# Attention output: transposes of the attended rows move from `acc` to the score banks, with the first tile turned in two parts and later tiles turned two ahead

A Trainium2 kernel in raw Bass, reviewed for correctness before it was run.

## The reference

~~~python
import numpy as np
import jax
import jax.numpy as jnp
def _softmax(x, axis=-1):
    return jax.nn.softmax(x, axis=axis)
def _gelu(x):
    return jax.nn.gelu(x, approximate=True)
def _silu(x):
    return jax.nn.silu(x)
def _sigmoid(x):
    return jax.nn.sigmoid(x)
def _layernorm(x, axis=-1, eps=1e-05):
    m = jnp.mean(x, axis=axis, keepdims=True)
    v = jnp.var(x, axis=axis, keepdims=True)
    return (x - m) / jnp.sqrt(v + eps)
def _scatter_add(tgt, idx, src, axis=0):
    return tgt.at[idx].add(src)
def _segment_sum(src, seg, n):
    return jax.ops.segment_sum(src, seg, n)
kernel_name = 'mk_xattn_ffn_d1_seqx_r4_77a25b'
def setup_inputs(seed: int=0):
    np.random.seed(seed)
    _w = jnp.asarray
    def _rec_inputs():
        import jax
        import jax.numpy as jnp
        _rk = jax.random.key(seed)
        x = 0.002226 + 0.9996 * jax.random.normal(jax.random.fold_in(_rk, 1), (4, 1024, 256), jnp.float32)
        _lenS = 1024 - jax.random.randint(jax.random.fold_in(_rk, 7), (4,), 0, max(1, 1024 // 4) + 1, jnp.int32)
        _lenS2 = 154 - jax.random.randint(jax.random.fold_in(_rk, 8), (4,), 0, max(1, 154 // 4) + 1, jnp.int32)
        _ctx_1024P = jax.random.normal(jax.random.fold_in(_rk, 11), (4, 16, 256), jnp.float32)
        _ctx_1024c = jax.random.dirichlet(jax.random.fold_in(_rk, 511), 0.3 * jnp.ones((16,), jnp.float32), (4, 154))
        _ctx_1024t = jnp.einsum('bsk,bkd->bsd', _ctx_1024c, _ctx_1024P)
        _ctx_1024t = _ctx_1024t * jax.lax.rsqrt(jnp.mean(jnp.square(_ctx_1024t)) + 1e-12) * 0.953939
        ctx_1024 = -0.000125008 + 0.999885 * (_ctx_1024t + 0.3 * jax.random.normal(jax.random.fold_in(_rk, 611), (4, 154, 256), jnp.float32))
        return (x, ctx_1024)
    x, ctx_1024 = _rec_inputs()
    def _L0_xattn_setup():
        import jax, jax.numpy as jnp
        import numpy as np
        EPS = 1e-05
        def layer_norm(x, g, b):
            mu = jnp.mean(x, axis=-1, keepdims=True)
            var = jnp.var(x, axis=-1, keepdims=True)
            return (x - mu) * jax.lax.rsqrt(var + EPS) * g + b
        key = jax.random.key(seed)
        ks = jax.random.split(key, 8)
        dim, heads, dim_head = (256, 16, 64)
        inner = heads * dim_head
        b, n, m = (8, 1024, 64)
        s = dim ** (-0.5)
        return {'x': jax.random.normal(ks[0], (b, n, dim), jnp.float32), 'latents': jax.random.normal(ks[1], (b, m, dim), jnp.float32), 'ln_m_g': jnp.ones((dim,), jnp.float32), 'ln_m_b': jnp.zeros((dim,), jnp.float32), 'ln_l_g': jnp.ones((dim,), jnp.float32), 'ln_l_b': jnp.zeros((dim,), jnp.float32), 'Wq': jax.random.normal(ks[2], (dim, inner), jnp.float32) * s, 'Wkv': jax.random.normal(ks[3], (dim, 2 * inner), jnp.float32) * s, 'Wout': jax.random.normal(ks[4], (inner, dim), jnp.float32) * s}
    _L0_xattn_all = _L0_xattn_setup()
    _L0_xattn_in = {k: v for k, v in _L0_xattn_all.items() if k in ('ln_m_g', 'ln_m_b', 'ln_l_g', 'ln_l_b', 'Wq', 'Wkv', 'Wout')}
    del _L0_xattn_all
    def _L0_ffn_setup():
        import jax, jax.numpy as jnp
        import numpy as np
        D_MODEL = 256
        D_HIDDEN = 1024
        NUM_EXPERTS = 8
        B, T = (2, 512)
        key = jax.random.key(seed)
        ks = jax.random.split(key, 8)
        s = 0.02
        x = jax.random.normal(ks[0], (B, T, D_MODEL), dtype=jnp.float32)
        Wg = jax.random.normal(ks[1], (D_MODEL, NUM_EXPERTS), dtype=jnp.float32) * s
        bg = jnp.zeros((NUM_EXPERTS,), dtype=jnp.float32)
        W1 = jax.random.normal(ks[2], (NUM_EXPERTS, D_MODEL, D_HIDDEN), dtype=jnp.float32) * s
        b1 = jnp.zeros((NUM_EXPERTS, D_HIDDEN), dtype=jnp.float32)
        W2 = jax.random.normal(ks[3], (NUM_EXPERTS, D_HIDDEN, D_MODEL), dtype=jnp.float32) * s
        b2 = jnp.zeros((NUM_EXPERTS, D_MODEL), dtype=jnp.float32)
        return {'x': x, 'Wg': Wg, 'bg': bg, 'W1': W1, 'b1': b1, 'W2': W2, 'b2': b2}
    _L0_ffn_all = _L0_ffn_setup()
    _L0_ffn_in = {k: v for k, v in _L0_ffn_all.items() if k in ('Wg', 'bg', 'W1', 'b1', 'W2', 'b2')}
    del _L0_ffn_all
    return {'x': x, 'ctx_1024': ctx_1024, 'L0_xattn_ln_m_g': _L0_xattn_in['ln_m_g'], 'L0_xattn_ln_m_b': _L0_xattn_in['ln_m_b'], 'L0_xattn_ln_l_g': _L0_xattn_in['ln_l_g'], 'L0_xattn_ln_l_b': _L0_xattn_in['ln_l_b'], 'L0_xattn_Wq': _L0_xattn_in['Wq'], 'L0_xattn_Wkv': _L0_xattn_in['Wkv'], 'L0_xattn_Wout': _L0_xattn_in['Wout'], 'L0_ffn_Wg': _L0_ffn_in['Wg'], 'L0_ffn_bg': _L0_ffn_in['bg'], 'L0_ffn_W1': _L0_ffn_in['W1'], 'L0_ffn_b1': _L0_ffn_in['b1'], 'L0_ffn_W2': _L0_ffn_in['W2'], 'L0_ffn_b2': _L0_ffn_in['b2']}
def reference(x, ctx_1024, L0_xattn_ln_m_g, L0_xattn_ln_m_b, L0_xattn_ln_l_g, L0_xattn_ln_l_b, L0_xattn_Wq, L0_xattn_Wkv, L0_xattn_Wout, L0_ffn_Wg, L0_ffn_bg, L0_ffn_W1, L0_ffn_b1, L0_ffn_W2, L0_ffn_b2):
    import jax
    import jax.numpy as jnp
    def _L0_xattn_ref(x, latents, ln_m_g, ln_m_b, ln_l_g, ln_l_b, Wq, Wkv, Wout):
        import jax, jax.numpy as jnp
        import numpy as np
        EPS = 1e-05
        def layer_norm(x, g, b):
            mu = jnp.mean(x, axis=-1, keepdims=True)
            var = jnp.var(x, axis=-1, keepdims=True)
            return (x - mu) * jax.lax.rsqrt(var + EPS) * g + b
        heads, dim_head = (16, 64)
        scale = dim_head ** (-0.5)
        x = layer_norm(x, ln_m_g, ln_m_b)
        lat = layer_norm(latents, ln_l_g, ln_l_b)
        b, m, _ = lat.shape
        q = lat @ Wq
        kv_input = jnp.concatenate([x, lat], axis=1)
        kv = kv_input @ Wkv
        k, v = jnp.split(kv, 2, axis=-1)
        def split_heads(t):
            return t.reshape(t.shape[0], t.shape[1], heads, dim_head).transpose(0, 2, 1, 3)
        q, k, v = (split_heads(q), split_heads(k), split_heads(v))
        dots = jnp.einsum('bhid,bhjd->bhij', q, k) * scale
        attn = jax.nn.softmax(dots, axis=-1)
        out = jnp.einsum('bhij,bhjd->bhid', attn, v)
        out = out.transpose(0, 2, 1, 3).reshape(b, m, heads * dim_head)
        return out @ Wout
    def _L0_ffn_ref(x, Wg, bg, W1, b1, W2, b2):
        import jax, jax.numpy as jnp
        import numpy as np
        D_MODEL = 256
        D_HIDDEN = 1024
        NUM_EXPERTS = 8
        B, T = (2, 512)
        gate_logits = jnp.einsum('btd,de->bte', x, Wg) + bg
        gate_scores = jax.nn.softmax(gate_logits, axis=-1)
        top1_idx = jnp.argmax(gate_scores, axis=-1)
        top1_mask = jax.nn.one_hot(top1_idx, NUM_EXPERTS, dtype=x.dtype)
        top1_weight = jnp.sum(gate_scores * top1_mask, axis=-1, keepdims=True)
        h = jax.nn.silu(jnp.einsum('btd,edh->bteh', x, W1) + b1)
        o = jnp.einsum('bteh,ehd->bted', h, W2) + b2
        y = jnp.sum(o * top1_mask[..., None], axis=2) * top1_weight
        return y
    x = x + _L0_xattn_ref(ctx_1024, _layernorm(x, axis=-1), L0_xattn_ln_m_g, L0_xattn_ln_m_b, L0_xattn_ln_l_g, L0_xattn_ln_l_b, L0_xattn_Wq, L0_xattn_Wkv, L0_xattn_Wout)
    x = x + _L0_ffn_ref(_layernorm(x, axis=-1), L0_ffn_Wg, L0_ffn_bg, L0_ffn_W1, L0_ffn_b1, L0_ffn_W2, L0_ffn_b2)
    return x
_drawn_inputs = setup_inputs
def setup_inputs(seed=0):
    import zlib
    import numpy as np
    out = dict(_drawn_inputs(seed))
    spreads = {'L0_xattn_ln_m_g': (1.0, 0.2),
     'L0_xattn_ln_m_b': (0.0, 0.289),
     'L0_xattn_ln_l_g': (1.0, 0.2),
     'L0_xattn_ln_l_b': (0.0, 0.1),
     'L0_ffn_bg': (0.0, 0.527),
     'L0_ffn_b1': (0.0, 0.8),
     'L0_ffn_b2': (0.0, 0.413)}
    factors = {'L0_ffn_W1': 2.823, 'L0_ffn_W2': 2.667}
    for name, (base, spread) in spreads.items():
        noise = np.random.default_rng([zlib.crc32(name.encode()), seed]).standard_normal(out[name].shape)
        drawn = base * np.exp(spread * noise) if base else spread * noise
        out[name] = jnp.asarray(drawn.astype(out[name].dtype))
    for name, factor in factors.items():
        out[name] = (out[name] * factor).astype(out[name].dtype)
    return out
~~~

## The kernel before

This version passed the check below.

Parts that the change does not touch are left out, as marked.

~~~python
import concourse.bass as bass
from concourse import mybir
from contextlib import ExitStack
F32 = mybir.dt.float32
F16 = mybir.dt.float16
I32 = mybir.dt.int32
ALU = mybir.AluOpType
ACT = mybir.ActivationFunctionType
AX = mybir.AxisListType
ds = bass.ds
P = 128
B, N, D = 4, 1024, 256
C = 154
H, DH = 16, 64
INNER = H * DH
E, F = 8, 1024
KD = D // P
NT = N // P
KEYS = N + C
JT = 10
TAIL = C - P
PAIRS = H // 2
CT = B * C
CTILES = -(-CT // P)
TOK = B * N
TT = TOK // P
EPS = 1e-5
SCALE = float(DH) ** -0.5
HALF = 512
SORTED = TT + E - 1
NOBODY = 2 * TOK
STATS = 6
MEAN, VARIANCE, INVERSE, WEIGHT, STAT = 0, 1, 2, 3, 4
ROW = D + STAT
MIDDLE = TOK // 2
COPY = 32
COPIES = 3
WIDE = N + P + COPIES * COPY
CW = 2 * P
def key_rows(j):
    return COPIES * COPY if j == JT - 1 else P
HEADS = B * H
MAX_TAILS = [(0, 1, 2), (3, 4, 5), (6, 7)]
VALUE_TILES = [(0, 1, 2), (3, 4, 5), (6, 7), (8, 9)]
QK = 3
AHEAD = 3
PROBS = 4
SPLITS = 4
SETS = 3
VROW = 2 * DH + 2
MAIN_PARTS = 6
LOW_PARTS = 3
LOW_ON_VECTOR = (JT - 1,)
LOW_ON_POOL = [j for j in range(JT) if j not in LOW_ON_VECTOR]
MAXIMA = [(t, c) for t in range(NT) for c in range(2)]
STEPS = [
# ... lines 57 to 67 left out
FIRST = sum(step.count("first") for step in STEPS)
# ... lines 69 to 76 left out
GATED_FROM = 4
TURN_PLACE, GATE_PLACE = (6, 3), (9, 3)
RSTD_STEP, NORM_STEP = 3, 4
CHOICE_PARTS = 9
POWERS_TILE, WEIGHED_TILE = 1, 5
# ... lines 82 to 84 left out
WEIGHTS = 2 * E
PIECES = HEADS // WEIGHTS
PIECE = D * F // P // PIECES
PIECE_STEPS = (2, 5)
def is_wanted(chunk):
    return chunk[1] < (HEADS // 2 if chunk[0] == "v" else HEADS)
def chunks_beside(h):
# ... lines 92 to 98 left out
    return made
def outputs_behind(h):
    return h // H if h % H == H - 1 else None
BEFORE = [("qk", 0, c) for c in range(QK)] + [("v", 0, g) for g in range(len(VALUE_TILES))] + \
    [("qk", 1, c) for c in range(QK)] + maxima(0, MAXIMA) + [("tail", 0, i) for i in range(len(MAX_TAILS))] + \
    maxima(1, MAXIMA[:2]) + [("turn", 0)] + maxima(1, MAXIMA[2:FIRST])
BESIDE = [chunks_beside(h) for h in range(HEADS)]
# ... lines 106 to 122 left out
NUMBER = {chunk: n for n, chunk in enumerate(in_order())}
# ... lines 124 to 133 left out
class Gate:
    def __init__(self, nc, stack, Wg, bg):
        def sb(name, shape, dt=F32):
            return stack.enter_context(nc.sbuf_tensor(name, shape, dt))
        def sem(name):
            return stack.enter_context(nc.semaphore(name))
# ... lines 140 to 169 left out
        self.steps = Steps(self.step, 0)
    def power(self, act, b):
        act.wait_ge(self.shifted_ready, b + 1)
        self.nc.scalar.activation(self.powers[:, :, :], self.shifted[:, :, :], ACT.Exp).then_inc(self.powers_ready, 1)
    def choose(self, dve, b, part):
        vector = self.nc.vector
        ts = slice(b * NT, b * NT + NT)
# ... lines 177 to 188 left out
        if part == 0:
            link(vector.tensor_reduce(self.top[:, :], logits, AX.X, ALU.max))
            vector.tensor_tensor(out=self.shifted[:, :, :], in0=logits, in1=per_token(self.top[:, :]),
                                 op=ALU.subtract).then_inc(self.shifted_ready, 1)
        elif part == 1:
            link(vector.tensor_tensor(out=self.marks[:, :, :], in0=logits, in1=per_token(self.top[:, :]),
# ... lines 195 to 220 left out
def attention(nc, x, ctx_in, ln, Wq, Wkv, Wout, x2_dram, gate, W1, W2, split_dram):
# ... lines 222 to 229 left out
    with stack:
        def sb(name, shape, dt):
            return stack.enter_context(nc.sbuf_tensor(name, shape, dt))
        def pb(name, shape, dt):
            return stack.enter_context(nc.psum_tensor(name, shape, dt))
        def sem(name):
            return stack.enter_context(nc.semaphore(name))
# ... lines 237 to 328 left out
        def group_of(group):
            if group == 0:
                return 4, context_parts, [sum(h) for h in C_HALVES]
            first = (group - 1) * N
            return 0, lambda w, i, cols: [(slice(0, cols), zx[w][:, :, first + i * HALF:first + i * HALF + cols])], \
                [HALF, HALF]
        def context_parts(w, i, cols):
            parts, at = [], i * HALF
            while at < i * HALF + cols:
                b, c = at // C, at % C
                n = min(C - c, i * HALF + cols - at)
                parts.append((slice(at - i * HALF, at - i * HALF + n), zc[w][:, :, b * CW + c:b * CW + c + n]))
                at += n
            return parts
        SUMS = NT // 2 * (DH + 1)
        sums_in_acc = acc[:, :].rearrange("p (i c) -> p i c", i=2)[:, :, 0:SUMS]
        C_ROWS = [min(P, CT - t * P) for t in range(CTILES)]
        C_HALVES = [C_ROWS[0:4], C_ROWS[4:]]
        X_HALVES = [[P] * 4, [P] * 4]
        def at_least(eng, s, value):
            if value > 0:
                eng.wait_ge(s, value)
        def bank_of(chunk):
            return aux[NUMBER[chunk] % 2]
        def copies(keys):
            return keys[:, N + P:WIDE].rearrange("p (m c) -> p m c", c=COPY)[:, :, 0:TAIL]
        def tail_of(keys):
            return keys[DH:P, N + P:KEYS].unsqueeze(1).to_broadcast([DH, COPIES - 1, TAIL])
        def value_bank(bank, g):
            return bank[:, 0:len(VALUE_TILES[g]) * P].rearrange("p (j c d) -> p j c d", c=2, d=DH)
        def value_half(pair, g, half):
            a, b = VALUE_TILES[g][0], VALUE_TILES[g][-1] + 1
            first = half * (DH + 2)
            return values[pair % 2][:, :, a:b, first:first + DH].rearrange("p c j d -> p j c d")
        def chunk_cols(c):
            return c * HALF, min(c * HALF + HALF, KEYS)
        def whole_program(head, put_out):
            for h in range(HEADS):
                head(h)
                if outputs_behind(h) is not None:
                    put_out(outputs_behind(h))
        def tile_ahead(h, j):
            return (h + 1, j + AHEAD - JT) if j + AHEAD >= JT else (h, j + AHEAD)
        def wait_high(eng, h, j):
            eng.wait_ge(high_done, JT * h + j + 1)
        def wait_low(eng, h, j):
            if j in LOW_ON_VECTOR:
                eng.wait_ge(low_on_vector, len(LOW_ON_VECTOR) * h + LOW_ON_VECTOR.index(j) + 1)
            else:
                eng.wait_ge(low_on_pool, len(LOW_ON_POOL) * h + LOW_ON_POOL.index(j) + 1)
        def prob(h, j):
            return probs[(JT * h + j) % PROBS]
        def halves(h, j):
            return [split[(JT * h + j) % SPLITS] for split in probs_split]
        block = stack.enter_context(nc.Block())
        @block.sync
        def _(sp):
            for i, v in enumerate(ln):
                sp.dma_start(ln_rows[2 * i:2 * i + 2, :], v.rearrange("(k p) -> k p", p=P)).then_inc(ln_loaded, 16)
            full = CTILES - 1
            sp.dma_start(x_stage[0][:, 0:full, :], ctx_rows[0:full * P, :].rearrange("(t p) d -> p t d", p=P))\
                .then_inc(x_loaded[0], 16)
            sp.dma_start(x_stage[0][0:C_ROWS[full], full, :], ctx_rows[full * P:CT, :]).then_inc(x_loaded[0], 16)
            for i in range(2):
                sp.dma_start(w_stage[i].rearrange("p (k n) -> p k n", k=KD), weights[i]).then_inc(w_loaded[i], 16)
            for b in range(B):
# ... lines 395 to 405 left out
            def load_piece(n):
                at_least(sp, piece_low, n)
                weight, part = n // PIECES, n % PIECES
                rows = (W1, W2)[weight % 2][weight // 2].rearrange("(k p) n -> p k n", p=P)
                if weight % 2:
                    ks = rows.shape[1] // PIECES
                    src = rows[:, part * ks:part * ks + ks, :]
                else:
# ... lines 414 to 485 left out
        def _(pool):
# ... lines 487 to 511 left out
            for i in range(2):
                pool.wait_ge(w_high, i + 1)
                nc.gpsimd.tensor_tensor(out=wqk[1][:, :, :, i, :].rearrange("p k h d -> p (k h) d"),
                                        in0=w_stage[i].rearrange("p (k d) -> p k d", d=DH),
                                        in1=wqk[0][:, :, :, i, :].rearrange("p k h d -> p (k h) d"),
                                        op=ALU.subtract).then_inc(w_low, 1)
            for i, w in enumerate((wv, wo)):
                pool.wait_ge(w_high, i + 3)
# ... lines 520 to 531 left out
            for h in range(HEADS):
                for j in range(JT):
# ... lines 534 to 538 left out
                    elif j == PIECE_STEPS[1]:
                        pool.wait_ge(piece_high, h + 1)
                        nc.gpsimd.tensor_tensor(out=piece_out[1][:, :], in0=piece_in[:, :], in1=piece_out[0][:, :],
                                                op=ALU.subtract).then_inc(piece_low, 1)
        @block.scalar
        def _(act):
            for i in range(2):
                act.wait_ge(w_loaded[i], 16)
                nc.scalar.activation(wqk[0][:, :, :, i, :].rearrange("p k h d -> p (k h) d"),
                                     w_stage[i].rearrange("p (k d) -> p k d", d=DH), ACT.Copy).then_inc(w_high, 1)
            def late_weight(i):
                w = (wv, wo)[i]
                act.wait_ge(w_loaded[i], 32)
                nc.scalar.activation(w[0][:, :, :].rearrange("p k n -> p (k n)"), w_stage[i], ACT.Copy)\
                    .then_inc(w_high, 1)
            def root(group):
                act.wait_ge(var_ready, group + 1)
                if group == 0:
                    nc.scalar.activation(std[:, 0:CTILES], mean_var[:, 0:CTILES, 1], ACT.Sqrt, bias=eps_col[:, :])\
# ... lines 558 to 561 left out
            def affine(group):
                param, dst, halves = group_of(group)
                for i, cols in enumerate(halves):
                    act.wait_ge(z_turned, 2 * group + i + 1)
                    if group >= 1:
                        act.wait_ge(z_low, 2 * group - 1 + i)
                    for k in range(KD):
                        last = nc.scalar.activation(probs[i][:, k * HALF:k * HALF + cols],
# ... lines 570 to 572 left out
                    last.then_inc(z_affine, 1)
                    act.wait_ge(z_affine, 2 * group + i + 1)
                    src = probs[i][:, :].rearrange("p (k c) -> p k c", k=KD)
                    for part, to in dst(0, i, cols):
                        last = nc.scalar.activation(to, src[:, :, part], ACT.Copy)
                    last.then_inc(z_high, 1)
            act.wait_ge(ones_ready, 1)
            root(0)
            act.wait_ge(ln_ready, 1)
            for group in range(B + 1):
                if group < B:
# ... lines 584 to 587 left out
            def exponent(h, j):
                act.wait_ge(score_full, JT * h + j + 1)
                before = JT * h + j - PROBS
                if before >= 0:
                    wait_low(act, before // JT, before % JT)
                act.sem_inc(act_turns, 1)
                r = key_rows(j)
                nc.scalar.activation(prob(h, j)[0:r, :], score[j % 2][0:r, :], ACT.Exp, scale=SCALE)\
                    .then_inc(exp_done, 1)
            def high_half(h, j):
                r = key_rows(j)
                at_least(act, av_done, 2 * (JT * h + j - SPLITS + 1))
                nc.scalar.activation(halves(h, j)[0][0:r, :], score[j % 2][0:r, :], ACT.Exp, scale=SCALE)\
                    .then_inc(high_done, 1)
            def head(h):
                for j in range(JT):
                    of, jj = tile_ahead(h, j)
                    if of < HEADS:
                        exponent(of, jj)
                        high_half(of, jj)
            def deviation(b, t):
                n = b * NT + t
                act.wait_ge(x2_aggregated, n + 1)
                nc.scalar.activation(x2_std[:, n:n + 1], gate.stat[:, n, VARIANCE:VARIANCE + 1], ACT.Sqrt, bias=eps_col[:, :])\
                    .then_inc(x2_std_ready, 1)
            def put_out(b):
                for t in range(NT + 2):
                    if t < NT:
                        act.wait_ge(att_turned, b * NT + t + 1)
                        act.sem_inc(act_turns, 1)
                        nc.scalar.activation(att_cols[0][t % 2][:, :, :].rearrange("p k t -> p (k t)"), acc[:, :],
                                             ACT.Copy).then_inc(att_high, 1)
                    if t == POWERS_TILE and b >= 1:
                        gate.power(act, b - 1)
                    if t >= 2:
                        deviation(b, t - 2)
            for j in range(AHEAD):
                exponent(0, j)
                high_half(0, j)
            whole_program(head, put_out)
        @block.vector
        def _(dve):
            for i in range(2):
                nc.vector.memset(k_low[i][:, N + P:WIDE], 0.0)
                nc.vector.memset(k_low[i][DH:DH + 1, 0:N + P], 1.0)
                for k in range(KD):
                    nc.vector.memset(zc[i][:, k, :].rearrange("p (b c) -> p b c", c=CW)[:, :, C:CW], 0.0)
            for i in range(SETS):
                nc.vector.memset(k_high[i][:, N + P:WIDE], 0.0)
            nc.vector.memset(neg_max[:, :], 0.0)
            for i in range(2):
                nc.vector.memset(values[i][:, :, 0:JT - 1, DH:DH + 2], 1.0)
                nc.vector.memset(values[i][:, :, JT - 1, DH:DH + 2], 0.0)
            nc.vector.memset(eps_square[:, :], EPS * EPS)
            nc.vector.memset(eps_col[:, :], EPS).then_inc(ones_ready, 1)
            nc.vector.memset(mean_var[:, :, :], 1.0).then_inc(z_step, 1)
            dve.wait_ge(z_step, 1)
            for i in range(2):
                nc.vector.memset(copies(k_low[i])[DH:DH + 1], 1.0)
                for copy in (0, 2):
                    last = nc.vector.memset(values[i][copy * COPY:copy * COPY + TAIL, :, JT - 1, DH:DH + 1], 1.0)
            last.then_inc(ones_ready, 1)
            dve.wait_ge(ln_turned, 1)
# ... lines 651 to 653 left out
            def normalise(group):
                rows, tiles = (x_stage[0], C_ROWS) if group == 0 else (x_stage[group % 2], [P] * NT)
                for t, r in enumerate(tiles):
                    last = nc.vector.bn_stats(stats[0:r, t, :], rows[0:r, t, :])
                steps.mark(last)
# ... lines 659 to 679 left out
            for b in range(B):
                dve.wait_ge(x_loaded[(b + 1) % 2], 16 * (b // 2 + 1) + (32 if b % 2 else 0))
                normalise(b + 1)
                split(b)
# ... lines 684 to 692 left out
            def consume(chunk):
                kind, g = chunk[0], chunk[1]
                bank, number = bank_of(chunk), NUMBER[chunk]
                if kind == "qk":
                    lo, hi = chunk_cols(chunk[2])
                    dve.wait_ge(aux_full, number + 1)
                    if chunk[2] == 0:
                        at_least(dve, arranged, MAIN_PARTS * 16 * g)
                        at_least(dve, low_arranged, LOW_PARTS * 16 * g)
                    nc.vector.tensor_copy(raw[0][:, lo:hi], bank[:, 0:hi - lo]).then_inc(raw_high, 1)
                    dve.wait_ge(raw_high, QK * g + chunk[2] + 1)
                    nc.vector.tensor_tensor(out=raw[1][:, lo:hi], in0=bank[:, 0:hi - lo], in1=raw[0][:, lo:hi],
                                            op=ALU.subtract).then_inc(aux_done, 1)
                elif kind == "v":
                    dve.wait_ge(aux_full, number + 1)
                    if chunk[2] == 0:
                        at_least(dve, av_done, 2 * JT * 2 * (g - 1))
                    nc.vector.tensor_copy(value_half(g, chunk[2], 0), value_bank(bank, chunk[2])).then_inc(values_high, 1)
                    dve.wait_ge(values_high, len(VALUE_TILES) * g + chunk[2] + 1)
                    high, low = [value_half(g, chunk[2], half) for half in range(2)]
                    made = value_bank(bank, chunk[2])
                    if chunk[2] == len(VALUE_TILES) - 1:
                        second = high[COPY:2 * COPY, 1]
                        nc.vector.tensor_tensor(out=second, in0=made[COPY:2 * COPY, 1], in1=second, op=ALU.subtract)
                        high, low, made = [a[:, 0:1] for a in (high, low, made)]
                    nc.vector.tensor_tensor(out=low, in0=made, in1=high, op=ALU.subtract).then_inc(aux_done, 1)
                elif kind == "max":
                    _, _, t, c = chunk
# ... lines 721 to 733 left out
                elif kind == "turn":
                    dve.wait_ge(aux_full, number + 1)
                    at_least(dve, max_sent, 16 * (g - 1))
                    nc.vector.tensor_copy(max_row[g % 2][:, :], bank[0:NT, 0:P]).then_inc(aux_done, 1)
                elif kind == "xt":
                    dve.wait_ge(aux_full, number + 1)
# ... lines 740 to 760 left out
            def normalise_rows(b, t):
                n = b * NT + t
                dve.wait_ge(x2_rstd_ready, n + 1)
                nc.vector.tensor_scalar(g_rows[t % 2][:, :], x2_keep[:, t, :], gate.stat[:, n, MEAN:MEAN + 1],
                                        gate.stat[:, n, INVERSE:INVERSE + 1], ALU.subtract, ALU.mult).then_inc(g_rows_ready, 1)
            def take_rows(h):
                for i in range(2):
                    dve.wait_ge(av_done, 2 * (JT * h + JT - 1) + i + 1)
                    sums = sums_in_acc[:, i, :].rearrange("p (t c) -> p t c", c=DH + 1)
                    ts = slice(i * (NT // 2), (i + 1) * (NT // 2))
                    nc.vector.reciprocal(recip[:, ts], sums[:, :, DH]).then_inc(recip_done, 1)
                    dve.wait_ge(recip_done, 2 * h + i + 1)
                    nc.vector.tensor_tensor(out=att_rows[:, ts, h % H, :], in0=sums[:, :, 0:DH],
                                            in1=recip[:, ts].unsqueeze(2).to_broadcast([P, NT // 2, DH]), op=ALU.mult)\
                        .then_inc(rows_taken, 1)
            def split_tile(h, j):
                if j in LOW_ON_VECTOR:
                    rows = slice(2 * COPY, 3 * COPY)
                    high = halves(h, j)[0][rows, :]
                    wait_high(dve, h, j)
                    nc.vector.tensor_tensor(out=high, in0=prob(h, j)[rows, :], in1=high,
                                            op=ALU.subtract).then_inc(low_on_vector, 1)
            def head(h):
                for j in range(JT):
                    for chunk in BESIDE[h][j]:
                        if chunk:
                            consume(chunk)
                    of, jj = tile_ahead(h, j)
                    if of < HEADS:
                        split_tile(of, jj)
                    if gated_beside(h):
                        b, t = gated_beside(h)
                        if t == 0 and j == RSTD_STEP:
                            inverse(b, range(NT))
                        if j == NORM_STEP:
                            normalise_rows(b, t)
                take_rows(h)
            def put_out(b):
                steps = output_chunks(b)
                for t in range(len(steps) + 1):
                    if t < NT:
                        dve.wait_ge(att_high, b * NT + t + 1)
                        nc.vector.tensor_tensor(out=att_cols[1][t % 2][:, :, :].rearrange("p k t -> p (k t)"),
                                                in0=acc[:, :],
                                                in1=att_cols[0][t % 2][:, :, :].rearrange("p k t -> p (k t)"),
                                                op=ALU.subtract).then_inc(att_low, 1)
                    if t >= 1:
                        for chunk in steps[t - 1]:
                            consume(chunk)
                    if b >= 1 and t < CHOICE_PARTS:
                        gate.choose(dve, b - 1, t)
                    if b == B - 1 and 0 <= t - 2 < NT:
                        inverse(b, [t - 2])
                        normalise_rows(b, t - 2)
            dve.wait_ge(gate_loaded, 32)
            dve.wait_ge(gate.consts, 11)
            for chunk in BEFORE:
                consume(chunk)
            for j in range(AHEAD):
                split_tile(0, j)
            whole_program(head, put_out)
        @block.tensor
        def _(pe):
            pe.wait_ge(ident_ready, 2)
            pe.wait_ge(ln_loaded, 64)
            nc.tensor.transpose(aux[0][:, 0:8], ln_rows[:, :], ident[0:8, 0:8]).then_inc(ln_turned, 1)
            def turn(rows, group, halves):
                pe.wait_ge(z_ready, group + 1)
                t = 0
                for i, half in enumerate(halves):
                    if group >= 1:
                        pe.wait_ge(z_affine, 2 * group + i - 1)
                    for q, r in enumerate(half):
                        for k in range(KD):
                            lo = k * HALF + q * P
                            last = nc.tensor.transpose(score[i][:, lo:lo + r], rows[0:r, t, k * P:k * P + P],
                                                       ident[0:r, 0:r])
                        t += 1
# ... lines 839 to 845 left out
            pe.wait_ge(gate_loaded, 32)
            def summed(out, pairs):
                for i, (a, b) in enumerate(pairs):
                    last = nc.tensor.matmul(out, a, b, start=(i == 0), stop=(i == len(pairs) - 1))
                return last
            def produce(chunk):
                bank, number = bank_of(chunk), NUMBER[chunk]
                at_least(pe, aux_done, number - 1)
                kind, g = chunk[0], chunk[1]
                if kind == "qk":
                    batch = g // H
                    lo, hi = chunk_cols(chunk[2])
                    pairs = []
                    for k in range(KD):
                        rhs = [z[:, k, batch * CW:batch * CW + C] for z in zc] if lo >= N else \
                            [z[:, k, batch * N + lo:batch * N + hi] for z in zx]
                        lhs = [m[:, k, g % H, :, :].rearrange("p c d -> p (c d)") for m in wqk]
                        pairs += [(lhs[0], rhs[0]), (lhs[0], rhs[1]), (lhs[1], rhs[0])]
                    last = summed(bank[:, 0:hi - lo], pairs)
                elif kind == "max":
                    _, _, t, c = chunk
                    if t == 0 and c == 0:
                        pe.wait_ge(arranged, MAIN_PARTS * 16 * (g + 1))
                    last = summed(bank[:, :], [(q_both[g % SETS][:, t * P:t * P + P],
                                                k_high[g % SETS][:, c * HALF:c * HALF + HALF])])
                elif kind == "tail":
                    for i, t in enumerate(MAX_TAILS[chunk[2]]):
                        last = summed(bank[:, i * C:i * C + C], [(q_both[g % SETS][:, t * P:t * P + P],
                                                                  k_high[g % SETS][:, N:KEYS])])
                elif kind == "xt":
                    pe.wait_ge(g_rows_ready, g * NT + chunk[2] + 1)
                    for k in range(KD):
                        last = nc.tensor.transpose(bank[:, k * P:k * P + P], g_rows[chunk[2] % 2][:, k * P:k * P + P],
                                                   ident[:, :])
                elif kind == "gate":
                    pe.wait_ge(aux_done, NUMBER["xt", g, chunk[2]] + 1)
                    last = summed(bank[:, 0:E], [(g_cols[chunk[2] % 2][:, k, :], gate.wg[:, k, :]) for k in range(KD)])
                elif kind == "out":
                    t = chunk[2]
                    pe.wait_ge(att_low, g * NT + t + 1)
                    pairs = []
                    for k in range(INNER // P):
                        lhs = [a[t % 2][:, k, :] for a in att_cols]
                        rhs = [w[:, k, :] for w in wo]
                        pairs += [(lhs[0], rhs[0]), (lhs[0], rhs[1]), (lhs[1], rhs[0])]
                    last = summed(bank[:, 0:D], pairs)
                elif kind == "turn":
                    pe.wait_ge(max_ready, g + 1)
                    last = nc.tensor.transpose(bank[:, 0:P], neg_max[:, :], ident[:, :])
                else:
                    batch, pair = g // PAIRS, g % PAIRS
                    for i, j in enumerate(VALUE_TILES[chunk[2]]):
                        pairs = []
                        for k in range(KD):
                            lhs = [z[:, k, batch * N + j * P:batch * N + j * P + P] for z in zx] if j < NT else \
                                [z[:, k, batch * CW + (j - NT) * P:batch * CW + (j - NT) * P + P] for z in zc]
                            rhs = [m[:, k, pair * P:pair * P + P] for m in wv]
                            pairs += [(lhs[0], rhs[0]), (lhs[0], rhs[1]), (lhs[1], rhs[0])]
                        last = summed(bank[:, i * P:i * P + P], pairs)
                last.then_inc(aux_full, 1)
            def scores(h, j, i):
                if i == 0:
                    at_least(pe, exp_done, JT * h + j - 1)
                    if JT * h + j >= 2:
                        wait_high(pe, (JT * h + j - 2) // JT, (j - 2) % JT)
                    if j == 0:
                        pe.wait_ge(low_arranged, LOW_PARTS * 16 * (h + 1))
                        pe.wait_ge(max_sent, 16 * (h + 1))
                r = key_rows(j)
                cols = slice(i * HALF, i * HALF + HALF)
                keys = slice(j * P, j * P + r)
                last = summed(score[j % 2][0:r, cols], [(k_high[h % SETS][:, keys], q_both[h % SETS][:, cols]),
                                                        (k_low[h % 2][:, keys], q_max[h % 2][:, cols])])
                if i == 1:
                    last.then_inc(score_full, 1)
            def weigh(h, j, i):
                if i == 0:
                    wait_low(pe, h, j)
                if j == 0:
                    at_least(pe, rows_taken, 2 * (h - 1) + i + 1)
                    if i == 0:
                        pe.wait_ge(aux_done, NUMBER["v", h // 2, len(VALUE_TILES) - 1] + 1)
                r = key_rows(j)
                value = values[h // 2 % 2][0:r, h % 2, j, :]
                copied = j == JT - 1
                for q in range(NT // 2):
                    out = sums_in_acc[:, i, q * (DH + 1):(q + 1) * (DH + 1)]
                    t = i * (NT // 2) + q
                    high, low = [half[0:r, t * P:t * P + P] for half in halves(h, j)]
                    last = nc.tensor.matmul(out, high, value[:, 0:DH + 1], start=(j == 0 and q == 0),
                                            stop=(copied and q == NT // 2 - 1))
                    if copied:
                        continue
                    nc.tensor.matmul(out[:, 0:DH], high, value[:, DH + 2:VROW], start=False, stop=False)
                    last = nc.tensor.matmul(out, low, value[:, 0:DH + 1], start=False, stop=False)
                last.then_inc(av_done, 1)
            def head(h):
                for j in range(JT):
                    of, jj = tile_ahead(h, j)
                    for i in range(2):
                        if of < HEADS:
                            scores(of, jj, i)
                        if BESIDE[h][j][i]:
                            produce(BESIDE[h][j][i])
                    for i in range(2):
                        weigh(h, j, i)
                        if BESIDE[h][j][2 + i]:
                            produce(BESIDE[h][j][2 + i])
            def turn_tile(b, t):
                if t >= 1:
                    pe.wait_ge(att_low, b * NT + t)
                for k in range(INNER // P):
                    last = nc.tensor.transpose(acc[:, k * P:k * P + P], att_rows[:, t, 2 * k:2 * k + 2, :]
                                               .rearrange("p h d -> p (h d)"), ident[:, :])
                last.then_inc(att_turned, 1)
            def put_out(b):
                pe.wait_ge(w_low, 4)
                pe.wait_ge(rows_taken, 2 * H * (b + 1))
                turn_tile(b, 0)
                for t, step in enumerate(output_chunks(b)):
                    if t + 1 < NT:
                        turn_tile(b, t + 1)
                    for chunk in step:
                        produce(chunk)
            for chunk in BEFORE:
                produce(chunk)
            for j in range(AHEAD):
                for i in range(2):
                    scores(0, j, i)
            whole_program(head, put_out)
def experts(nc, x2_dram, gate, split_dram, b1, b2, out):
    out_rows = out.rearrange("b n d -> (b n) d")
    KF = F // P
    BANK = HALF // P
    OWN = 4
    stack = ExitStack()
    with stack:
        def sb(name, shape, dt):
            return stack.enter_context(nc.sbuf_tensor(name, shape, dt))
        def pb(name, shape, dt):
            return stack.enter_context(nc.psum_tensor(name, shape, dt))
        def sem(name):
            return stack.enter_context(nc.semaphore(name))
        ident = gate.ident
        w1 = [sb(f"w1_{i}", [P, E, KD, F], F16) for i in range(2)]
        w2 = sb("w2", [P, E, KF, 2, D], F16)
        b2_all = sb("b2_all", [P, E, D], F32)
        b1_rows = sb("b1_rows", [E * KF, P], F32)
        b1_cols = sb("b1_cols", [P, E * KF], F32)
# ... lines 995 to 1010 left out
        QUARTER = TT // 4
# ... lines 1012 to 1064 left out
        turns = {e: sem("e_turns_" + e) for e in ("pool", "dve", "act")}
        def at_least(eng, s, value, carry=None):
            if isinstance(value, int) and value <= 0:
                return
# ... lines 1069 to 1130 left out
        @block.scalar
        def _(act):
            gate.power(act, B - 1)
            act.wait_ge(tile_ready, 1)
            def z_high_half(i, u):
                if not exists(i, u):
                    return
                at_least(act, z_turned, number(i, u) + 1)
                nc.scalar.activation(z_split[0][u % 2], turned[u % 2][:, 0:D].rearrange("p (k t) -> p k t", t=P),
                                     ACT.Copy).then_inc(z_high, 1)
            def hidden_layer(i, u, half):
                if not exists(i, u):
# ... lines 1143 to 1154 left out
                nc.scalar.activation(halves_of(hidden_split[0][u % 2], half), hidden[u % 2][:, half * HALF:half * HALF + HALF],
                                     ACT.Copy).then_inc(h_high, 1)
            z_high_half(0, 0)
            z_high_half(0, 1)
# ... lines 1159 to 1165 left out
        def _(dve):
# ... lines 1167 to 1209 left out
            link(nc.vector.tensor_reduce(tile_f[:, :], past[:, :, :], AX.X, ALU.add))
            nc.vector.tensor_scalar(tile_expert[:, :], tile_f[:, :], float(E - 1), None, ALU.min).then_inc(tile_ready, 1)
            dve.wait_ge(tile_ready, 1)
            dve.wait_ge(owners_summed, 1)
# ... lines 1214 to 1222 left out
            def normalise_rows(i, u):
# ... lines 1224 to 1229 left out
                nc.vector.tensor_scalar(z_rows[u % 2], own[:, 0:D], own[:, D + MEAN:D + MEAN + 1],
                                        own[:, D + INVERSE:D + INVERSE + 1], ALU.subtract, ALU.mult).then_inc(z_ready, 1)
            def z_low_half(i, u):
                if not exists(i, u):
                    return
                at_least(dve, z_high, number(i, u) + 1)
                nc.vector.tensor_tensor(out=z_split[1][u % 2],
                                        in0=turned[u % 2][:, 0:D].rearrange("p (k t) -> p k t", t=P),
                                        in1=z_split[0][u % 2], op=ALU.subtract).then_inc(z_done, 1)
            def hidden_low(i, u, half):
                if not exists(i, u):
# ... lines 1241 to 1275 left out
        def _(pe):
# ... lines 1277 to 1280 left out
            nc.tensor.matmul(turned[0][:, 0:E], gate.upper[:, :], counted[:, :], start=True, stop=True)
            nc.tensor.matmul(turned[1][:, 0:E], gate.ones[:, :], counted[:, :], start=True, stop=True).then_inc(ranks, 1)
            for q in range(4):
                pe.wait_ge(rows_spread, q + 2)
# ... lines 1285 to 1349 left out
def build_kernel(nc, x, ctx_1024, lmg, lmb, llg, llb, Wq, Wkv, Wout, Wg, bg, W1, b1, W2, b2, out):
    x2 = nc.dram_tensor("x2", (TOK, ROW), F32, kind="Internal").ap()
    halves = [nc.dram_tensor("halves0", (E, 2, P, KD * F), F16, kind="Internal").ap(),
              nc.dram_tensor("halves1", (E, P, F // P, 2, D), F16, kind="Internal").ap()]
# ... lines 1354 to 1357 left out
_INS = ['x', 'ctx_1024', 'L0_xattn_ln_m_g', 'L0_xattn_ln_m_b', 'L0_xattn_ln_l_g', 'L0_xattn_ln_l_b',
        'L0_xattn_Wq', 'L0_xattn_Wkv', 'L0_xattn_Wout', 'L0_ffn_Wg', 'L0_ffn_bg', 'L0_ffn_W1', 'L0_ffn_b1',
        'L0_ffn_W2', 'L0_ffn_b2']
def kernel(**inputs):
# ... lines 1362 to 1366 left out
    for name in _INS:
        a = np.ascontiguousarray(inputs[name])
        arrays["in_" + name] = a
        args.append(nc.dram_tensor("in_" + name, a.shape, mybir.dt.from_np(a.dtype), kind="ExternalInput").ap())
    out = nc.dram_tensor("out", (B, N, D), F32, kind="ExternalOutput").ap()
# ... lines 1372 to 1375 left out
~~~

## The change

The change takes the attended-row transposes out of `acc` and puts them in the two `score` tensors, which lie idle once the next head's first three key tiles have been exponentiated. Seven of the eight head pairs of tile 0 are turned before the last `weigh` of a batch, and those of tile 1 just after it, so only the last pair must wait for the last head's rows. ScalarE, VectorE and the output matmul take tile 0 in two parts to match. Later tiles alternate between the two score tensors, each turned right after the output product that frees its bank, so that turning, splitting and multiplying overlap.

~~~diff
--- before.py
+++ after.py
@@ -366,8 +366,19 @@
             for h in range(HEADS):
                 head(h)
                 if outputs_behind(h) is not None:
                     put_out(outputs_behind(h))
+        EARLY = range(PAIRS - 1)
+        PARTS = [EARLY, range(PAIRS - 1, PAIRS)]
+        TURNS = NT + 1
+        def turn_bank(t):
+            return score[(t + 1) % 2]
+        def turns_of(b, t, part=1):
+            return TURNS * b + (part + 1 if t == 0 else t + 2)
+        def last_scored(h, i):
+            return (h + 1, 2 - i) if h + 1 < HEADS else (h, JT - 2 + i)
+        def columns(ks):
+            return slice(ks.start * P, ks.stop * P)
         def tile_ahead(h, j):
             return (h + 1, j + AHEAD - JT) if j + AHEAD >= JT else (h, j + AHEAD)
         def wait_high(eng, h, j):
             eng.wait_ge(high_done, JT * h + j + 1)
@@ -612,12 +623,13 @@
                     .then_inc(x2_std_ready, 1)
             def put_out(b):
                 for t in range(NT + 2):
                     if t < NT:
-                        act.wait_ge(att_turned, b * NT + t + 1)
-                        act.sem_inc(act_turns, 1)
-                        nc.scalar.activation(att_cols[0][t % 2][:, :, :].rearrange("p k t -> p (k t)"), acc[:, :],
-                                             ACT.Copy).then_inc(att_high, 1)
+                        for part, ks in enumerate(PARTS if t == 0 else [range(PAIRS)]):
+                            act.wait_ge(att_turned, turns_of(b, t, part))
+                            act.sem_inc(act_turns, 1)
+                            nc.scalar.activation(att_cols[0][t % 2][:, :, :].rearrange("p k t -> p (k t)")[:, columns(ks)],
+                                                 turn_bank(t)[:, columns(ks)], ACT.Copy).then_inc(att_high, 1)
                     if t == POWERS_TILE and b >= 1:
                         gate.power(act, b - 1)
                     if t >= 2:
                         deviation(b, t - 2)
@@ -798,13 +810,13 @@
             def put_out(b):
                 steps = output_chunks(b)
                 for t in range(len(steps) + 1):
                     if t < NT:
-                        dve.wait_ge(att_high, b * NT + t + 1)
-                        nc.vector.tensor_tensor(out=att_cols[1][t % 2][:, :, :].rearrange("p k t -> p (k t)"),
-                                                in0=acc[:, :],
-                                                in1=att_cols[0][t % 2][:, :, :].rearrange("p k t -> p (k t)"),
-                                                op=ALU.subtract).then_inc(att_low, 1)
+                        for part, ks in enumerate(PARTS if t == 0 else [range(PAIRS)]):
+                            high, low = [a[t % 2][:, :, :].rearrange("p k t -> p (k t)")[:, columns(ks)] for a in att_cols]
+                            dve.wait_ge(att_high, turns_of(b, t, part))
+                            nc.vector.tensor_tensor(out=low, in0=turn_bank(t)[:, columns(ks)], in1=high,
+                                                    op=ALU.subtract).then_inc(att_low, 1)
                     if t >= 1:
                         for chunk in steps[t - 1]:
                             consume(chunk)
                     if b >= 1 and t < CHOICE_PARTS:
@@ -881,15 +893,17 @@
                     pe.wait_ge(aux_done, NUMBER["xt", g, chunk[2]] + 1)
                     last = summed(bank[:, 0:E], [(g_cols[chunk[2] % 2][:, k, :], gate.wg[:, k, :]) for k in range(KD)])
                 elif kind == "out":
                     t = chunk[2]
-                    pe.wait_ge(att_low, g * NT + t + 1)
-                    pairs = []
-                    for k in range(INNER // P):
-                        lhs = [a[t % 2][:, k, :] for a in att_cols]
-                        rhs = [w[:, k, :] for w in wo]
-                        pairs += [(lhs[0], rhs[0]), (lhs[0], rhs[1]), (lhs[1], rhs[0])]
-                    last = summed(bank[:, 0:D], pairs)
+                    parts = PARTS if t == 0 else [range(PAIRS)]
+                    for part, ks in enumerate(parts):
+                        pe.wait_ge(att_low, turns_of(g, t, part))
+                        for k in ks:
+                            lhs = [a[t % 2][:, k, :] for a in att_cols]
+                            rhs = [w[:, k, :] for w in wo]
+                            for i, (m, n) in enumerate(((0, 0), (0, 1), (1, 0))):
+                                last = nc.tensor.matmul(bank[:, 0:D], lhs[m], rhs[n], start=(k == 0 and i == 0),
+                                                        stop=(k == PAIRS - 1 and i == 2))
                 elif kind == "turn":
                     pe.wait_ge(max_ready, g + 1)
                     last = nc.tensor.transpose(bank[:, 0:P], neg_max[:, :], ident[:, :])
                 else:
@@ -946,28 +960,34 @@
                         if of < HEADS:
                             scores(of, jj, i)
                         if BESIDE[h][j][i]:
                             produce(BESIDE[h][j][i])
+                    if j == JT - 1 and outputs_behind(h) is not None:
+                        pe.wait_ge(rows_taken, 2 * h)
+                        wait_high(pe, *last_scored(h, 1))
+                        turn_pairs(0, EARLY).then_inc(att_turned, 1)
                     for i in range(2):
                         weigh(h, j, i)
                         if BESIDE[h][j][2 + i]:
                             produce(BESIDE[h][j][2 + i])
-            def turn_tile(b, t):
-                if t >= 1:
-                    pe.wait_ge(att_low, b * NT + t)
-                for k in range(INNER // P):
-                    last = nc.tensor.transpose(acc[:, k * P:k * P + P], att_rows[:, t, 2 * k:2 * k + 2, :]
+            def turn_pairs(t, ks):
+                for k in ks:
+                    last = nc.tensor.transpose(turn_bank(t)[:, k * P:k * P + P], att_rows[:, t, 2 * k:2 * k + 2, :]
                                                .rearrange("p h d -> p (h d)"), ident[:, :])
-                last.then_inc(att_turned, 1)
+                return last
             def put_out(b):
                 pe.wait_ge(w_low, 4)
+                h = H * b + H - 1
+                wait_high(pe, *last_scored(h, 0))
+                turn_pairs(1, EARLY)
                 pe.wait_ge(rows_taken, 2 * H * (b + 1))
-                turn_tile(b, 0)
+                turn_pairs(0, PARTS[1]).then_inc(att_turned, 1)
+                turn_pairs(1, PARTS[1]).then_inc(att_turned, 1)
                 for t, step in enumerate(output_chunks(b)):
-                    if t + 1 < NT:
-                        turn_tile(b, t + 1)
                     for chunk in step:
                         produce(chunk)
+                        if chunk[0] == "out" and t + 2 < NT:
+                            turn_pairs(t + 2, range(PAIRS)).then_inc(att_turned, 1)
             for chunk in BEFORE:
                 produce(chunk)
             for j in range(AHEAD):
                 for i in range(2):
~~~

## The check

The check is the build for the chip, then a run in the instruction-level simulator with its race detector on. The run must end, and the outputs must be finite and agree with the reference within bounds. The ways it can end:

A. it passes
B. a data race: two accesses to the same memory (SBUF, PSUM or DRAM) that nothing orders, a PSUM bank conflict among them
C. a semaphore race: a wait that different increments can meet, or an increment or clear that is not ordered with a wait and can change what the wait sees
D. deadlock or hang: instructions wait on each other for ever, whether the build finds the cycle, the simulator stops, or the run times out
E. NaN or inf turns up in an output or on the way
F. wrong values: finite, but they differ from the reference by more than the check allows
G. a read of memory that was never written or still holds another tile's data, or an access out of bounds
H. the build refuses the kernel: no space, an operand or instruction that the hardware rules do not allow, or a check of the builder such as low-precision accumulation
I. the chip stops the program with an error

## The review, before the run

**Semaphore counts.** `TURNS` is 9. Per batch PE increments `att_turned` once for tile 0 early, once for tile 0's last pair, once for tile 1, and six times for tiles 2 to 7, which makes nine. `turns_of` gives 9b+1 and 9b+2 for tile 0, then 9b+3 to 9b+9. ACT and DVE increment `att_high` and `att_low` nine times in the same order. Each semaphore has one producer engine, so no wait can be met by a foreign increment. In `put_out`, `act_turns` now rises by nine instead of eight per batch. No wait on it is visible, and a sequencer increment could not order data anyway.

**Taking over the score banks.** `turn_bank(0)` is `score[1]` and `turn_bank(1)` is `score[0]`. For h < 63 the last tiles scored there are (h+1,1) and (h+1,2). For h = 63 they are (63,9) and (63,8). `last_scored` returns exactly these, and `wait_high` covers both ACT reads because the exponent precedes the high half on the same engine. Safe.

**`att_rows`.** The early turn reads heads 0 to 13 after `pe.wait_ge(rows_taken, 2 * h)`, so heads through 14 are written. The concurrent `take_rows(h)` writes head 15 only. The next batch's `take_rows` follows DVE's wait for tile 7. Safe.

**Reuse from tile 2 on.** `turn_pairs(t + 2, ...)` follows `produce(("out", b, t))`, which waited for `att_low` of tile t. Both readers of that score tensor are therefore finished. `att_cols[t % 2]` is protected by PE order. `scores(h+1, 3)` comes after the waits of outputs 6 and 7. Safe.

**Deadlock.** At j = 9 the wait for (h+1,1) needs `weigh(h,7)`, already issued. In `put_out` the wait for (h+1,2) needs `weigh(h,8)`, also issued. Tile s is turned in step s-2, earlier than before, so no cycle appears with `xt` or `deviation`.

**Accumulation and shapes.** The output group starts at k = 0, i = 0 and stops at k = 7, i = 2, with the old product order. The slices 0:896 and 896:1024 match the seven pairs and the last pair. The values are unchanged.

**Tile 0's two parts: the least trusted place.** A `score` tensor holds 1024 fp32 columns, or two 2 KiB banks: 0:512 and 512:1024. `EARLY` ends at column 896, so the cut falls inside the second bank. After `att_turned` reaches 9b+1, ACT reads `turn_bank(0)[:, 0:896]`. DVE reads the same columns after `att_high` reaches 9b+1.

PE meanwhile writes columns 896:1024 of that second bank with `turn_pairs(0, PARTS[1])`. Before it stand the waits on `w_low`, on `high_done` for (h+1,2), and `pe.wait_ge(rows_taken, 2 * H * (b + 1))`. None waits for `att_high` or `att_low` of part 0. ACT's part 0 copy comes after the `high_done` increment PE waits for. DVE's part 0 subtract comes after the `take_rows` that releases PE. So the PE write is unordered with both reads.

The bytes differ, but the bank and all 128 partitions are the same. The Trainium skill's page on PSUM states that two engines on one bank and quadrant collide even at disjoint columns, reads against reads included. ACT's part 1 read is also unordered with DVE's part 0 read.

The overlap is likely in time. DVE starts an 896-column PSUM read as soon as `take_rows` ends, the same event that frees PE to write. ACT's part 0 copy runs while PE turns tile 1's early pairs and reaches tile 0's last pair. The old code waited for the whole `att_low` before touching `acc` again. Tile 1 escapes because its only increment follows all eight pairs.

This pattern first arises at the end of batch 0 and returns in every batch. Only a detector blind to banks would let it through.

A 0.16, B 0.75, C 0.02, D 0.03, E 0.005, F 0.015, G 0.01, H 0.005, I 0.005

Forecast: B

## The result

The version failed with a data race.

~~~text
PsumBankConflict: PSUM bank conflict (core 0): PE WRITE(score1) and the earlier Activation READ(score1) both use PSUM bank 3, partitions 0-31, and nothing orders them: the earlier instruction is Activation instruction #369 and engine PE is only synchronized with Activation instructions through #368. Two engines may not access one 2048-byte PSUM bank within the same 32-partition quadrant at the same time, reads included and whether or not their bytes overlap (here partitions 0-127 on Activation and 0-127 on PE): the bank is one single-ported RAM per partition and the hardware does not arbitrate. On trn2 the NEFF runs to completion and NRT reports TRAINIUM_NC_ERROR_TYPE_PSUM_COLLISION (NRT_EXEC_COMPLETED_WITH_ERR, code 1004), a colliding read can return corrupted data and a colliding Activation or DVE write is mostly dropped; measured for every pairing of a PE write, an Activation read or write and a DVE read or write in one block, clean across quadrants and across banks. Order the two with a semaphore wait, or put them on different banks. (neuron-cc's scheduler fences such pairs, in a pass concourse does not run; Tile serializes the accesses to each PSUM bank.)
Prior Instruction I-4541 : ACT Activation out=[dt.float16@att_cols00_set:[[1024, 128], [1, 896]]] in=[dt.float32@score1_set:[[1024, 128], [1, 896]], 0, 1, 0] func=ActivationFunctionType.Copy  update:S[att_high]++1
Current Instruction I-19953 :  PE Matmult wait:S[rows_taken]>=32 out=[dt.float32@score1_set+896:[[1024, 128], [1, 128]]] in=[dt.float32@ident_set:[[128, 128], [1, 128]], dt.float32@att_rows_set+896:[[8192, 128], [1, 128]]] start_tensor_calc=True stop_tensor_calc=True is_transpose=True tile_size=(128, 128) tile_position=(0, 0)  update:S[att_turned]++1
~~~

## The repair

A later version passed the same check. Against the failing version:

~~~diff
--- before.py
+++ after.py
@@ -364,20 +364,20 @@
             return c * HALF, min(c * HALF + HALF, KEYS)
         def whole_program(head, put_out):
             for h in range(HEADS):
                 head(h)
                 if outputs_behind(h) is not None:
                     put_out(outputs_behind(h))
         EARLY = range(PAIRS - 1)
         PARTS = [EARLY, range(PAIRS - 1, PAIRS)]
         TURNS = NT + 1
-        def turn_bank(t):
-            return score[(t + 1) % 2]
+        def turn_bank(t, ks):
+            return acc if t == 0 and ks != EARLY else score[(t + 1) % 2]
         def turns_of(b, t, part=1):
             return TURNS * b + (part + 1 if t == 0 else t + 2)
         def last_scored(h, i):
             return (h + 1, 2 - i) if h + 1 < HEADS else (h, JT - 2 + i)
         def columns(ks):
             return slice(ks.start * P, ks.stop * P)
         def tile_ahead(h, j):
             return (h + 1, j + AHEAD - JT) if j + AHEAD >= JT else (h, j + AHEAD)
         def wait_high(eng, h, j):
@@ -622,19 +622,19 @@
                 nc.scalar.activation(x2_std[:, n:n + 1], gate.stat[:, n, VARIANCE:VARIANCE + 1], ACT.Sqrt, bias=eps_col[:, :])\
                     .then_inc(x2_std_ready, 1)
             def put_out(b):
                 for t in range(NT + 2):
                     if t < NT:
                         for part, ks in enumerate(PARTS if t == 0 else [range(PAIRS)]):
                             act.wait_ge(att_turned, turns_of(b, t, part))
                             act.sem_inc(act_turns, 1)
                             nc.scalar.activation(att_cols[0][t % 2][:, :, :].rearrange("p k t -> p (k t)")[:, columns(ks)],
-                                                 turn_bank(t)[:, columns(ks)], ACT.Copy).then_inc(att_high, 1)
+                                                 turn_bank(t, ks)[:, columns(ks)], ACT.Copy).then_inc(att_high, 1)
                     if t == POWERS_TILE and b >= 1:
                         gate.power(act, b - 1)
                     if t >= 2:
                         deviation(b, t - 2)
             for j in range(AHEAD):
                 exponent(0, j)
                 high_half(0, j)
             whole_program(head, put_out)
         @block.vector
@@ -808,19 +808,19 @@
                             normalise_rows(b, t)
                 take_rows(h)
             def put_out(b):
                 steps = output_chunks(b)
                 for t in range(len(steps) + 1):
                     if t < NT:
                         for part, ks in enumerate(PARTS if t == 0 else [range(PAIRS)]):
                             high, low = [a[t % 2][:, :, :].rearrange("p k t -> p (k t)")[:, columns(ks)] for a in att_cols]
                             dve.wait_ge(att_high, turns_of(b, t, part))
-                            nc.vector.tensor_tensor(out=low, in0=turn_bank(t)[:, columns(ks)], in1=high,
+                            nc.vector.tensor_tensor(out=low, in0=turn_bank(t, ks)[:, columns(ks)], in1=high,
                                                     op=ALU.subtract).then_inc(att_low, 1)
                     if t >= 1:
                         for chunk in steps[t - 1]:
                             consume(chunk)
                     if b >= 1 and t < CHOICE_PARTS:
                         gate.choose(dve, b - 1, t)
                     if b == B - 1 and 0 <= t - 2 < NT:
                         inverse(b, [t - 2])
                         normalise_rows(b, t - 2)
@@ -965,19 +965,19 @@
                         pe.wait_ge(rows_taken, 2 * h)
                         wait_high(pe, *last_scored(h, 1))
                         turn_pairs(0, EARLY).then_inc(att_turned, 1)
                     for i in range(2):
                         weigh(h, j, i)
                         if BESIDE[h][j][2 + i]:
                             produce(BESIDE[h][j][2 + i])
             def turn_pairs(t, ks):
                 for k in ks:
-                    last = nc.tensor.transpose(turn_bank(t)[:, k * P:k * P + P], att_rows[:, t, 2 * k:2 * k + 2, :]
+                    last = nc.tensor.transpose(turn_bank(t, ks)[:, k * P:k * P + P], att_rows[:, t, 2 * k:2 * k + 2, :]
                                                .rearrange("p h d -> p (h d)"), ident[:, :])
                 return last
             def put_out(b):
                 pe.wait_ge(w_low, 4)
                 h = H * b + H - 1
                 wait_high(pe, *last_scored(h, 0))
                 turn_pairs(1, EARLY)
                 pe.wait_ge(rows_taken, 2 * H * (b + 1))
                 turn_pairs(0, PARTS[1]).then_inc(att_turned, 1)
~~~

## Why

The fault is an order missing between PE and the readers of tile 0's first part, inside one PSUM bank.

`EARLY = range(PAIRS - 1)` cuts tile 0 after seven of eight pairs, at column 7 × 128 = 896. `turn_bank(0)` is `score[1]`, which holds 1024 fp32 columns, or two banks of 512. Column 896 lies inside the second of them, which the message calls bank 3. Both parts of the tile therefore use that bank on all 128 partitions.

The events in batch 0 are these:

1. In `head(15)` at `j == JT - 1`, PE runs `turn_pairs(0, EARLY).then_inc(att_turned, 1)`.
2. ACT meets `act.wait_ge(att_turned, turns_of(b, t, part))` with value 1 and copies columns 0 to 895. This is the prior instruction in the message, with 896 columns and an update of `att_high`.
3. In `put_out`, PE waits on `w_low`, on `wait_high(pe, *last_scored(h, 0))` and on `pe.wait_ge(rows_taken, 2 * H * (b + 1))`. The last value is 2 × 16 × 1 = 32, as in the message.
4. PE then runs `turn_pairs(0, PARTS[1])`, which writes `score1_set+896`.

The `high_done` wait covers ACT only up to the high half of tile 2 of head 16. The part 0 copy is the next engine instruction in ACT's code. That fits the message's pair, synchronized through #368 with the reader at #369, though the numbering itself is not printed against the source. `rows_taken` comes from VectorE, which has not waited for that copy by then. No wait on `att_high` or `att_low` stands before the write.

By the same reading, two more pairs had no order. One is VectorE's part 0 subtract against the PE write. The other is that subtract against ACT's part 1 copy. The output printed holds one report, so neither was shown by a tool.

The repair's decisive line is `return acc if t == 0 and ks != EARLY else score[(t + 1) % 2]`. Pair 7 of tile 0 now goes to `acc`, in other banks than part 0. The added `ks` argument in `turn_pairs`, in ACT's copy and in VectorE's subtract makes writer and readers choose the same tensor. All three unordered pairs then touch different banks, so this is a cure and not a silenced check.

The use of `acc` is ordered by lines already present:

- The `rows_taken` wait of 32 means that VectorE has finished reading the sums there.
- ACT and VectorE read pair 7 after `att_turned` and `att_high`.
- PE waits for part 1's `att_low` in the output product of tile 0, before the next head's `weigh` writes `acc`.

The semaphore counts, the waits, `PARTS`, `last_scored` and the split output product are untouched by the repair, though the fault needed the cut that `PARTS` makes. Tile 1 is also turned in two goes into one tensor. It is safe because only its last transpose increments `att_turned`, so no reader starts between them.

A wait on part 0's `att_low` before `turn_pairs(0, PARTS[1])` would also order the report's pair and VectorE's read, at the cost of some overlap (not run).

The evidence does not show whether ACT's copy and the PE write met in simulated time. The detector reports a missing order, not a measured overlap.

## On a chip

It can do harm on a chip: the Trainium skill's page on PSUM says that such accesses to one bank and quadrant are not arbitrated, that disjoint columns still collide, that the run ends with status 1004 and that colliding reads mostly return wrong data. By the code, VectorE's 896-column subtract may be the likelier collider, since it follows the very `take_rows` that releases PE, while ACT's copy may already have ended. Whether either overlap occurs in a given run is not shown.

## The review in hindsight

The forecast and the cause were right. The deciding step was to set the cut at column 896 against the 512-column bank and then list every wait before `turn_pairs(0, PARTS[1])`: "None waits for `att_high` or `att_low` of part 0." The report names that write and ACT's part 0 copy, in batch 0, as the review placed them.

Two statements went further than the code supports. "ACT's part 0 copy runs while PE turns tile 1's early pairs and reaches tile 0's last pair" is a claim about timing that no line proves. The missing order was enough for the forecast.

The remark on `act_turns`, that "a sequencer increment could not order data anyway", is too broad. `act.sem_inc(act_turns, 1)` follows `act.wait_ge(att_turned, ...)` in ACT's stream, so an engine waiting on it would inherit that wait, though the increment by itself does not show the completion of ACT's own copies. This did not affect the result.

## What to carry to other kernels

When a PSUM tile is split by columns so that one part can be read while another is still being written, put the cut on a bank boundary or give the parts different banks; disjoint columns of one bank and quadrant are not enough. For the second part's write, list every wait before it and ask whether one of them covers each reader of the first part. Check pairs of readers on different engines too, since reads against reads in one bank and quadrant also collide.
